# Earlier prefetch of the input blocks on the sync engine's load queue in a sorted-expert FFN, with the matching start of the per-expert load loop

A Trainium2 kernel in raw Bass, reviewed for correctness before it was run.

## The reference

~~~python
import numpy as np
import jax
import jax.numpy as jnp
def _softmax(x, axis=-1):
    return jax.nn.softmax(x, axis=axis)
def _gelu(x):
    return jax.nn.gelu(x, approximate=True)
def _silu(x):
    return jax.nn.silu(x)
def _sigmoid(x):
    return jax.nn.sigmoid(x)
def _layernorm(x, axis=-1, eps=1e-05):
    m = jnp.mean(x, axis=axis, keepdims=True)
    v = jnp.var(x, axis=axis, keepdims=True)
    return (x - m) / jnp.sqrt(v + eps)
def _scatter_add(tgt, idx, src, axis=0):
    return tgt.at[idx].add(src)
def _segment_sum(src, seg, n):
    return jax.ops.segment_sum(src, seg, n)
kernel_name = 'mk_cond_seq_d1_seqx_r4_e78fef'
def setup_inputs(seed: int=0):
    np.random.seed(seed)
    _w = jnp.asarray
    def _rec_inputs():
        import jax
        import jax.numpy as jnp
        _rk = jax.random.key(seed)
        x = -0.0002928 + 1 * jax.random.normal(jax.random.fold_in(_rk, 1), (32, 64, 256), jnp.float32)
        _lenS = 64 - jax.random.randint(jax.random.fold_in(_rk, 7), (32,), 0, max(1, 64 // 4) + 1, jnp.int32)
        _lenS2 = 64 - jax.random.randint(jax.random.fold_in(_rk, 8), (32,), 0, max(1, 64 // 4) + 1, jnp.int32)
        itok_B_0_7 = jax.random.randint(jax.random.fold_in(_rk, 11), (32,), 0, 8, jnp.int32)
        return (x, itok_B_0_7)
    x, itok_B_0_7 = _rec_inputs()
    def _L0_cond_setup():
        import jax, jax.numpy as jnp
        import numpy as np
        E, H, I = (8, 256, 1024)
        B, S = (4, 256)
        LN_EPS = 1e-12
        key = jax.random.key(seed)
        ks = jax.random.split(key, 8)
        x = jax.random.normal(ks[0], (B, S, H), dtype=jnp.float32)
        expert_idx = jax.random.randint(ks[1], (B,), 0, E, dtype=jnp.int64)
        Wi = jax.random.normal(ks[2], (E, H, I), dtype=jnp.float32) * 0.02
        bi = jnp.zeros((E, I), dtype=jnp.float32)
        Wo = jax.random.normal(ks[3], (E, I, H), dtype=jnp.float32) * 0.02
        bo = jnp.zeros((E, H), dtype=jnp.float32)
        gamma = jnp.ones((E, H), dtype=jnp.float32)
        beta = jnp.zeros((E, H), dtype=jnp.float32)
        return {'input_tensor': x, 'expert_idx': expert_idx, 'Wi': Wi, 'bi': bi, 'Wo': Wo, 'bo': bo, 'gamma': gamma, 'beta': beta}
    _L0_cond_all = _L0_cond_setup()
    _L0_cond_in = {k: v for k, v in _L0_cond_all.items() if k in ('Wi', 'bi', 'Wo', 'bo', 'gamma', 'beta')}
    del _L0_cond_all
    return {'x': x, 'itok_B_0_7': itok_B_0_7, 'L0_cond_Wi': _L0_cond_in['Wi'], 'L0_cond_bi': _L0_cond_in['bi'], 'L0_cond_Wo': _L0_cond_in['Wo'], 'L0_cond_bo': _L0_cond_in['bo'], 'L0_cond_gamma': _L0_cond_in['gamma'], 'L0_cond_beta': _L0_cond_in['beta']}
def reference(x, itok_B_0_7, L0_cond_Wi, L0_cond_bi, L0_cond_Wo, L0_cond_bo, L0_cond_gamma, L0_cond_beta):
    import jax
    import jax.numpy as jnp
    def _L0_cond_ref(input_tensor, expert_idx, Wi, bi, Wo, bo, gamma, beta):
        import jax, jax.numpy as jnp
        import numpy as np
        E, H, I = (8, 256, 1024)
        B, S = (4, 256)
        LN_EPS = 1e-12
        Wi_b = Wi[expert_idx]
        bi_b = bi[expert_idx]
        Wo_b = Wo[expert_idx]
        bo_b = bo[expert_idx]
        g_b = gamma[expert_idx]
        be_b = beta[expert_idx]
        h = jax.nn.gelu(jnp.einsum('bsh,bhi->bsi', input_tensor, Wi_b) + bi_b[:, None, :], approximate=False)
        o = jnp.einsum('bsi,bih->bsh', h, Wo_b) + bo_b[:, None, :]
        r = o + input_tensor
        mu = jnp.mean(r, axis=-1, keepdims=True)
        var = jnp.mean(jnp.square(r - mu), axis=-1, keepdims=True)
        y = (r - mu) * jax.lax.rsqrt(var + LN_EPS)
        return y * g_b[:, None, :] + be_b[:, None, :]
    x = _L0_cond_ref(x, itok_B_0_7, L0_cond_Wi, L0_cond_bi, L0_cond_Wo, L0_cond_bo, L0_cond_gamma, L0_cond_beta)
    return x
_drawn_inputs = setup_inputs
def setup_inputs(seed=0):
    import zlib
    import numpy as np
    out = dict(_drawn_inputs(seed))
    spreads = {'L0_cond_bi': (0.0, 0.1),
     'L0_cond_bo': (0.0, 0.1),
     'L0_cond_gamma': (1.0, 0.2),
     'L0_cond_beta': (0.0, 0.1)}
    factors = {}
    for name, (base, spread) in spreads.items():
        noise = np.random.default_rng([zlib.crc32(name.encode()), seed]).standard_normal(out[name].shape)
        drawn = base * np.exp(spread * noise) if base else spread * noise
        out[name] = jnp.asarray(drawn.astype(out[name].dtype))
    for name, factor in factors.items():
        out[name] = (out[name] * factor).astype(out[name].dtype)
    return out
~~~

## The kernel before

This version passed the check below.

~~~python
from contextlib import ExitStack
import concourse.bass as bass
from concourse import mybir
FP32 = mybir.dt.float32
I32 = mybir.dt.int32
ALU = mybir.AluOpType
ACT = mybir.ActivationFunctionType
P = 128
LN_EPS = 1e-12
def expert_ffn(nc, x, idx, Wi, bi, Wo, bo, gamma, beta, out):
    B, S, H = x.shape
    E, _, I = Wi.shape
    PAIR = P // S
    HC, IC = H // P, I // P
    MAX_BLOCKS = (B + E) // PAIR
    TILES = MAX_BLOCKS + 2
    SLOTS_X = TILES * PAIR
    LN_STEPS = 4
    assert PAIR == 2
    T_SRC, T_VALID, T_EXPERT, T_BEGIN, T_END = 0, SLOTS_X, 2 * SLOTS_X, 3 * SLOTS_X, 3 * SLOTS_X + E
    T_ALL = 3 * SLOTS_X + 2 * E
    ctx = ExitStack()
    with ctx:
        def sb(name, shape, dt=FP32):
            return ctx.enter_context(nc.sbuf_tensor(name, shape, dt))
        def pb(name, shape, dt=FP32):
            return ctx.enter_context(nc.psum_tensor(name, shape, dt))
        def sem(name):
            return ctx.enter_context(nc.semaphore(name))
        wi = sb("wi", [P, E, HC, I])
        wo = sb("wo", [P, E, IC, H])
        x_in = sb("x_in", [P, 2, H])
        xs = sb("xs", [P, TILES + 1, H])
        xT = sb("xT", [P, 2, HC, P])
        h = sb("h", [P, IC, P])
        biT = sb("biT", [P, E * IC])
        bi_rows = sb("bi_rows", [E * IC, P])
        bo_bc = sb("bo_bc", [P, E, H])
        gamma_bc = sb("gamma_bc", [P, E, H])
        beta_bc = sb("beta_bc", [P, E, H])
        ident = sb("ident", [P, P])
        r = sb("r", [P, H])
        centred = sb("centred", [P, H])
        stats = sb("stats", [P, 6])
        meanvar = sb("meanvar", [P, 2])
        var_eps = sb("var_eps", [P, 1])
        minus_half = sb("minus_half", [P, 1])
        rstd = sb("rstd", [P, 1])
        scratch = sb("scratch", [P, 1])
        idx_i = sb("idx_i", [B, 1], I32)
        idx_f = sb("idx_f", [B, 1])
        expert_iota = sb("expert_iota", [B, E])
        slot_iota = sb("slot_iota", [B, SLOTS_X])
        sample_iota = sb("sample_iota", [B, 1])
        before = sb("before", [B, B])
        ones = sb("ones", [B, B])
        onehot = sb("onehot", [B, E])
        pairs_i = sb("pairs_i", [B, E], I32)
        halved_i = sb("halved_i", [B, E], I32)
        nblocks = sb("nblocks", [B, E])
        ends = sb("ends", [B, 2 * E])
        place = sb("place", [B, E])
        placed = sb("placed", [B, E])
        slot_of = sb("slot_of", [B, 1])
        perm = sb("perm", [B, SLOTS_X])
        table = sb("table", [1, T_ALL], I32)
        preact = pb("preact", [P, IC // 2, 512])
        sums = pb("sums", [P, 512])[:, 0:H]
        xT_ps = pb("xT_ps", [P, 512])
        tab_ps = pb("tab_ps", [P, 512])
        def xs_row(n):
            return xs[:, bass.ds(n, 1), :].rearrange("p o h -> p (o h)")
        def preact_chunk(c):
            return preact[:, c // 2, (c % 2) * P:(c % 2 + 1) * P]
        idx_loaded = sem("idx_loaded")
        bi_loaded = sem("bi_loaded")
        bo_loaded = sem("bo_loaded")
        rows_loaded = sem("rows_loaded")
        wi_loaded = [sem(f"wi_loaded{e}") for e in range(E)]
        wo_loaded = [sem(f"wo_loaded{e}") for e in range(E)]
        x_loaded = sem("x_loaded")
        x_loaded_1 = sem("x_loaded_1")
        const_step = sem("const_step")
        sort_step = sem("sort_step")
        ranked = sem("ranked")
        permuted = sem("permuted")
        table_ready = sem("table_ready")
        biT_ps_ready = sem("biT_ps_ready")
        biT_ready = sem("biT_ready")
        xT_ps_ready = sem("xT_ps_ready")
        xT_ready = sem("xT_ready")
        preact_ready = sem("preact_ready")
        gelu_done = sem("gelu_done")
        h_used = sem("h_used")
        x_biased = sem("x_biased")
        sums_free = sem("sums_free")
        ln_step = sem("ln_step")
        var_ready = sem("var_ready")
        rstd_ready = sem("rstd_ready")
        y_ready = sem("y_ready")
        stored = sem("stored")
        block = ctx.enter_context(nc.Block())
        def load_wi(eng, e):
            eng.dma_start(wi[:, e, :, :], Wi[e, :, :].rearrange("(k p) n -> p k n", p=P)).then_inc(wi_loaded[e], 16)
        def load_wo(eng, e):
            eng.dma_start(wo[:, e, :, :], Wo[e, :, :].rearrange("(c p) n -> p c n", p=P)).then_inc(wo_loaded[e], 16)
        def load_rows(eng, dst, src, done):
            eng.dma_start(dst[:, :, :].rearrange("p e h -> p (e h)"),
                          src.rearrange("e h -> (e h)").partition_broadcast(P)).then_inc(done, 16)
        def in_buffer(t):
            return int(isinstance(t, int) and t == 1)
        def entry(eng, at, hi, lo=0):
            return eng.value_load(table[0:1, bass.ds(at, 1)], min_val=lo, max_val=hi)
        def all_blocks(eng):
            return entry(eng, T_END + E - 1, MAX_BLOCKS, B // PAIR)
        @block.sync
        def _(sp):
            sp.dma_start(idx_i[:, :], idx.rearrange("(b o) -> b o", o=1)).then_inc(idx_loaded, 16)
            sp.dma_start(bi_rows[:, :], bi.rearrange("e (c p) -> (e c) p", p=P)).then_inc(bi_loaded, 16)
            sp.wait_ge(table_ready, 1)
            def load_block(t):
                b0 = entry(sp, PAIR * t, B - 1)
                b1 = entry(sp, PAIR * t + 1, B - 1)
                if not isinstance(t, int):
                    sp.wait_ge(x_biased, t)
                elif t == 2:
                    sp.wait_ge(x_biased, 1)
                for half, b in enumerate((b0, b1)):
                    sp.dma_start(x_in[half * S:(half + 1) * S, in_buffer(t), :],
                                 x[bass.ds(b, 1), :, :].rearrange("o s h -> (o s) h")).then_inc(x_loaded_1 if in_buffer(t) else x_loaded, 16)
            load_block(0)
            load_block(1)
            load_wo(sp, 0)
            load_block(2)
            load_rows(sp, gamma_bc, gamma, rows_loaded)
            load_rows(sp, beta_bc, beta, rows_loaded)
            for e in range(E):
                if e + 1 < E:
                    load_wi(sp, e + 1)
                    load_wo(sp, e + 1)
                begin = entry(sp, T_BEGIN + e, MAX_BLOCKS)
                first = sp.snap(begin + (begin < 1))
                end = entry(sp, T_END + e, MAX_BLOCKS)
                with sp.If(first < end):
                    with sp.Fori(first + 2, end + 2) as t:
                        load_block(t)
                    sp.nop()
                with sp.Else():
                    sp.nop()
        @block.gpsimd
        def _(pool):
            nc.gpsimd.iota(expert_iota[:, :], [[1, E]], base=0, channel_multiplier=0,
                           allow_small_or_imprecise_dtypes=True).then_inc(const_step, 1)
            nc.gpsimd.iota(slot_iota[:, :], [[1, SLOTS_X]], base=0, channel_multiplier=0,
                           allow_small_or_imprecise_dtypes=True).then_inc(const_step, 1)
            nc.gpsimd.iota(sample_iota[:, :], [[0, 1]], base=0, channel_multiplier=1,
                           allow_small_or_imprecise_dtypes=True).then_inc(const_step, 1)
            nc.gpsimd.memset(ones[:, :], 1.0).then_inc(const_step, 1)
            nc.gpsimd.memset(ident[:, :], 0.0).then_inc(const_step, 1)
            nc.gpsimd.memset(minus_half[:, :], -0.5).then_inc(const_step, 1)
            pool.wait_ge(const_step, 6)
            nc.gpsimd.affine_select(out=before[:, :], in_=ones[:, :], compare_op=ALU.is_gt, fill=0.0, base=0,
                                    pattern=[[1, B]], channel_multiplier=-1).then_inc(const_step, 1)
            nc.gpsimd.affine_select(out=ident[:, :], in_=ident[:, :], compare_op=ALU.not_equal, fill=1.0, base=0,
                                    pattern=[[-1, P]], channel_multiplier=1).then_inc(const_step, 1)
            pool.wait_ge(table_ready, 1)
            blocks = all_blocks(pool)
            with pool.Fori(0, blocks) as j:
                pool.wait_ge(var_ready, j + 1)
                nc.gpsimd.tensor_tensor(rstd[:, :], var_eps[:, :], minus_half[:, :], ALU.pow).then_inc(rstd_ready, 1)
                pool.wait_ge(y_ready, j + 1)
                b0 = entry(pool, j * PAIR, B - 1)
                pool.dma_start(out[bass.ds(b0, 1), :, :].rearrange("o s h -> (o s) h"),
                               xs_row(j + 1)[0:S, :]).then_inc(stored, 16)
                b1 = entry(pool, j * PAIR + 1, B - 1)
                valid = entry(pool, j * PAIR + (T_VALID + 1), 1)
                with pool.If(valid > 0):
                    pool.dma_start(out[bass.ds(b1, 1), :, :].rearrange("o s h -> (o s) h"),
                                   xs_row(j + 1)[S:P, :]).then_inc(stored, 16)
                with pool.Else():
                    pool.nop()
            pool.wait_ge(stored, 16 * B)
        @block.scalar
        def _(act):
            load_wi(act, 0)
            load_rows(act, bo_bc, bo, bo_loaded)
            act.sem_inc(gelu_done, IC)
            act.sem_inc(h_used, IC)
            act.wait_ge(const_step, 8)
            nc.scalar.activation(scratch[:, :], minus_half[:, :], ACT.Gelu)
            act.wait_ge(table_ready, 1)
            act.wait_ge(biT_ready, 1)
            blocks = all_blocks(act)
            with act.Fori(0, blocks) as j:
                e = entry(act, j * PAIR + T_EXPERT, E - 1)
                for c in range(IC):
                    if c % 2 == 0:
                        act.wait_ge(preact_ready, j * IC + (c + 2))
                    act.wait_ge(h_used, j * IC + (c + 1))
                    nc.scalar.activation(h[:, c, :], preact_chunk(c), ACT.Gelu,
                                         bias=biT[:, bass.ds(e * IC + c, 1)]).then_inc(gelu_done, 1)
        @block.vector
        def _(dve):
            steps = [0]
            def chain(ins):
                steps[0] += 1
                ins.then_inc(sort_step, 1)
                dve.wait_ge(sort_step, steps[0])
            dve.wait_ge(idx_loaded, 16)
            dve.wait_ge(const_step, 8)
            chain(nc.vector.tensor_copy(idx_f[:, :], idx_i[:, :]))
            chain(nc.vector.tensor_scalar(onehot[:, :], expert_iota[:, :], idx_f[:, 0:1], None, ALU.is_equal))
            dve.wait_ge(ranked, 1)
            chain(nc.vector.tensor_scalar(pairs_i[:, :], tab_ps[0:B, E:2 * E], float(PAIR - 1), None, ALU.add))
            chain(nc.vector.tensor_scalar(halved_i[:, :], pairs_i[:, :], 1, None, ALU.logical_shift_right))
            chain(nc.vector.tensor_copy(nblocks[:, :], halved_i[:, :]))
            chain(nc.vector.tensor_tensor_scan(ends[:, E:2 * E], ones[:, 0:E], nblocks[:, :], 0.0, ALU.mult, ALU.add))
            chain(nc.vector.tensor_tensor(ends[:, 0:E], ends[:, E:2 * E], nblocks[:, :], ALU.subtract))
            chain(nc.vector.scalar_tensor_tensor(place[:, :], ends[:, 0:E], float(PAIR), tab_ps[0:B, 0:E],
                                                 ALU.mult, ALU.add))
            chain(nc.vector.tensor_tensor(placed[:, :], place[:, :], onehot[:, :], ALU.mult))
            chain(nc.vector.reduce_sum(slot_of[:, :], placed[:, :], mybir.AxisListType.X))
            chain(nc.vector.tensor_scalar(perm[:, :], slot_iota[:, :], slot_of[:, 0:1], None, ALU.is_equal))
            dve.wait_ge(permuted, 1)
            chain(nc.vector.tensor_copy(table[0:1, T_BEGIN:T_ALL], ends[0:1, :]))
            nc.vector.tensor_copy(table[0:1, 0:T_BEGIN], tab_ps[0:1, 2 * E:2 * E + 3 * SLOTS_X]).then_inc(table_ready, 1)
            dve.wait_ge(table_ready, 1)
            dve.wait_ge(biT_ps_ready, 1)
            nc.vector.tensor_copy(biT[:, :], tab_ps[:, 256:256 + E * IC]).then_inc(biT_ready, 1)
            def take_xT(t):
                dve.wait_ge(xT_ps_ready, t + 1)
                nc.vector.tensor_copy(xT[:, bass.ds(t % 2, 1), :, :].rearrange("p o k n -> p (o k n)"),
                                      xT_ps[:, 0:H]).then_inc(xT_ready, 1)
                e = entry(dve, t * PAIR + T_EXPERT, E - 1)
                nc.vector.tensor_tensor(xs_row(t + 1), x_in[:, in_buffer(t), :], bo_bc[:, bass.ds(e, 1), :].rearrange("p o h -> p (o h)"),
                                        ALU.add).then_inc(x_biased, 1)
            def layer_norm(n):
                e = entry(dve, n * PAIR + (T_EXPERT - PAIR), E - 1)
                dve.wait_ge(x_biased, n)
                dve.wait_ge(h_used, n * IC + IC)
                row = xs_row(n)
                nc.vector.tensor_tensor(r[:, :], sums, row, ALU.add).then_inc(sums_free, 1)
                dve.wait_ge(sums_free, n + 1)
                nc.vector.bn_stats(stats[:, :], r[:, :]).then_inc(ln_step, 1)
                dve.wait_ge(ln_step, n * LN_STEPS + 1)
                dve.sem_inc(ln_step, 1)
                nc.vector.bn_aggr(meanvar[:, :], stats[:, :]).then_inc(ln_step, 1)
                dve.wait_ge(ln_step, n * LN_STEPS + 3)
                nc.vector.tensor_scalar(var_eps[:, :], meanvar[:, 1:2], LN_EPS, None, ALU.add).then_inc(var_ready, 1)
                nc.vector.scalar_tensor_tensor(centred[:, :], r[:, :], meanvar[:, 0:1],
                                               gamma_bc[:, bass.ds(e, 1), :].rearrange("p o h -> p (o h)"),
                                               ALU.subtract, ALU.mult).then_inc(ln_step, 1)
                dve.wait_ge(ln_step, n * LN_STEPS + 4)
                dve.wait_ge(rstd_ready, n)
                nc.vector.scalar_tensor_tensor(row, centred[:, :], rstd[:, 0:1],
                                               beta_bc[:, bass.ds(e, 1), :].rearrange("p o h -> p (o h)"),
                                               ALU.mult, ALU.add).then_inc(y_ready, 1)
            dve.sem_inc(sums_free, 1)
            dve.sem_inc(ln_step, LN_STEPS)
            dve.wait_ge(bo_loaded, 16)
            blocks = all_blocks(dve)
            take_xT(0)
            take_xT(1)
            dve.wait_ge(rows_loaded, 16 * 2)
            with dve.Fori(0, blocks) as j:
                take_xT(j + 2)
                with dve.If(j > 0):
                    layer_norm(j)
                with dve.Else():
                    dve.nop()
            layer_norm(blocks)
        @block.tensor
        def _(pe):
            pe.wait_ge(const_step, 8)
            pe.wait_ge(sort_step, 2)
            nc.tensor.matmul(tab_ps[0:B, 0:E], before[:, :], onehot[:, :], start=True, stop=True)
            nc.tensor.matmul(tab_ps[0:B, E:2 * E], ones[:, :], onehot[:, :], start=True, stop=True).then_inc(ranked, 1)
            pe.wait_ge(sort_step, 11)
            for n, column in enumerate((sample_iota, ones, idx_f)):
                at = 2 * E + n * SLOTS_X
                last = nc.tensor.matmul(tab_ps[0:1, at:at + SLOTS_X], column[:, 0:1], perm[:, :], start=True, stop=True)
            last.then_inc(permuted, 1)
            pe.wait_ge(bi_loaded, 16)
            pe.wait_ge(table_ready, 1)
            nc.tensor.transpose(tab_ps[:, 256:256 + E * IC], bi_rows[:, :],
                                ident[0:E * IC, 0:E * IC]).then_inc(biT_ps_ready, 1)
            def transpose_x(t):
                if isinstance(t, int):
                    pe.wait_ge(x_loaded_1 if t else x_loaded, 16 * PAIR)
                else:
                    pe.wait_ge(x_loaded, t * (16 * PAIR))
                if not isinstance(t, int) or t > 0:
                    pe.wait_ge(xT_ready, t)
                for k in range(HC):
                    last = nc.tensor.transpose(xT_ps[:, k * P:(k + 1) * P],
                                               x_in[:, in_buffer(t), k * P:(k + 1) * P], ident[:, :])
                last.then_inc(xT_ps_ready, 1)
            def first_product(j, e):
                pe.wait_ge(xT_ready, j + 1)
                for c in range(IC):
                    if c % 2 == 0:
                        pe.wait_ge(gelu_done, j * IC + (c + 2))
                    for k in range(HC):
                        last = nc.tensor.matmul(preact_chunk(c), wi[:, e, k, c * P:(c + 1) * P],
                                                xT[:, bass.ds(j % 2, 1), k, :].rearrange("p o n -> p (o n)"),
                                                start=(k == 0), stop=(k == HC - 1))
                    last.then_inc(preact_ready, 1)
            def second_product(n):
                pe.wait_ge(sums_free, n)
                e = entry(pe, n * PAIR + (T_EXPERT - PAIR), E - 1)
                for c in range(IC):
                    pe.wait_ge(gelu_done, n * IC + (c + 1))
                    nc.tensor.matmul(sums, h[:, c, :],
                                     wo[:, bass.ds(e, 1), c, :].rearrange("p o n -> p (o n)"),
                                     start=(c == 0), stop=(c == IC - 1)).then_inc(h_used, 1)
            transpose_x(0)
            transpose_x(1)
            for e in range(E):
                begin = entry(pe, T_BEGIN + e, MAX_BLOCKS)
                end = entry(pe, T_END + e, MAX_BLOCKS)
                with pe.If(begin < end):
                    pe.wait_ge(wi_loaded[e], 16)
                    with pe.Fori(begin, end) as j:
                        first_product(j, e)
                        transpose_x(j + 2)
                        pe.wait_ge(wo_loaded[e], 16)
                        with pe.If(j > 0):
                            second_product(j)
                        with pe.Else():
                            pe.nop()
                    pe.nop()
                with pe.Else():
                    pe.nop()
            second_product(all_blocks(pe))
INPUTS = ["x", "itok_B_0_7", "L0_cond_Wi", "L0_cond_bi", "L0_cond_Wo", "L0_cond_bo", "L0_cond_gamma", "L0_cond_beta"]
def kernel(**inputs):
    import numpy as np
    import concourse.bacc as bacc
    from concourse.bass_utils import run_bass_kernel_spmd
    nc = bacc.Bacc("TRN2", target_bir_lowering=False, num_devices=1)
    arrays, args = {}, []
    for name in INPUTS:
        a = np.ascontiguousarray(inputs[name])
        arrays[name + "_dram"] = a
        args.append(nc.dram_tensor(name + "_dram", a.shape, mybir.dt.from_np(a.dtype), kind="ExternalInput").ap())
    y = nc.dram_tensor("y_dram", inputs["x"].shape, FP32, kind="ExternalOutput").ap()
    expert_ffn(nc, *args, y)
    result = run_bass_kernel_spmd(nc, [arrays], core_ids=[0])
    return result.results[0]["y_dram"]
~~~

## The change

The kernel sorts 32 samples by expert into pairs of 64 rows, then runs each 128-row block through the FFN and the layer norm of its expert. The change issues the load of block 3 in the prologue, between the gamma and beta broadcasts, so that it no longer queues behind the next expert's weight loads. The prologue wait is extended to static blocks above 2, so the shared x buffer is refilled only after its previous block has been consumed. The per-expert loop on the sync engine now starts at block 4, through `first = sp.snap(begin + (begin < 1) + (begin < 2))`.

~~~diff
--- before.py
+++ after.py
@@ -122,25 +122,26 @@
                 b0 = entry(sp, PAIR * t, B - 1)
                 b1 = entry(sp, PAIR * t + 1, B - 1)
                 if not isinstance(t, int):
                     sp.wait_ge(x_biased, t)
-                elif t == 2:
-                    sp.wait_ge(x_biased, 1)
+                elif t > 1:
+                    sp.wait_ge(x_biased, 1 if t == 2 else t)
                 for half, b in enumerate((b0, b1)):
                     sp.dma_start(x_in[half * S:(half + 1) * S, in_buffer(t), :],
                                  x[bass.ds(b, 1), :, :].rearrange("o s h -> (o s) h")).then_inc(x_loaded_1 if in_buffer(t) else x_loaded, 16)
             load_block(0)
             load_block(1)
             load_wo(sp, 0)
             load_block(2)
             load_rows(sp, gamma_bc, gamma, rows_loaded)
+            load_block(3)
             load_rows(sp, beta_bc, beta, rows_loaded)
             for e in range(E):
                 if e + 1 < E:
                     load_wi(sp, e + 1)
                     load_wo(sp, e + 1)
                 begin = entry(sp, T_BEGIN + e, MAX_BLOCKS)
-                first = sp.snap(begin + (begin < 1))
+                first = sp.snap(begin + (begin < 1) + (begin < 2))
                 end = entry(sp, T_END + e, MAX_BLOCKS)
                 with sp.If(first < end):
                     with sp.Fori(first + 2, end + 2) as t:
                         load_block(t)
~~~

## The check

The check is the build for the chip, then a run in the instruction-level simulator with its race detector on. The run must end, and the outputs must be finite and agree with the reference within bounds. The ways it can end:

A. it passes
B. a data race: two accesses to the same memory (SBUF, PSUM or DRAM) that nothing orders, a PSUM bank conflict among them
C. a semaphore race: a wait that different increments can meet, or an increment or clear that is not ordered with a wait and can change what the wait sees
D. deadlock or hang: instructions wait on each other for ever, whether the build finds the cycle, the simulator stops, or the run times out
E. NaN or inf turns up in an output or on the way
F. wrong values: finite, but they differ from the reference by more than the check allows
G. a read of memory that was never written or still holds another tile's data, or an access out of bounds
H. the build refuses the kernel: no space, an operand or instruction that the hardware rules do not allow, or a check of the builder such as low-precision accumulation
I. the chip stops the program with an error

## The review, before the run

Sizes: B=32, E=8, PAIR=2, MAX_BLOCKS=20, TILES=22, SLOTS_X=44. There are 16 to 20 blocks, so blocks 2 and 3 always exist.

**Loop start, safe.** Blocks 0 to 3 are now static, so the loop must begin at t=4.
- begin=0 gives first=2, begin=1 gives 2, and begin≥2 gives begin.
- With `Fori(first + 2, end + 2)`, every t from 4 to blocks+1 is loaded exactly once.
- An empty expert, or one ending at 1 or 2, fails `first < end` and is skipped. Ranges such as 0→1→3 also work.
- The largest t is 21, so the highest index entry is 43, inside the table.

**Buffer and count of `x_in`, safe.** `in_buffer(3)` is 0, and `x_loaded` counts blocks 0, 2, 3 and so on. After blocks 0, 2 and 3 it is 96, which matches `pe.wait_ge(x_loaded, t * (16 * PAIR))` at t=3. The overwrite of buffer 0 by block 3 must follow the read of block 2. `x_biased`≥3 is the increment of `take_xT(2)`, which itself follows the transposes of block 2 through `xT_ps_ready`. The value 3 is therefore the right one for this hazard.

**Order of waits on the sync queue, the least trusted place.** Its program is now:
1. Blocks 0 and 1, wo[0], then block 2 after `x_biased`≥1.
2. `load_rows(sp, gamma_bc, gamma, rows_loaded)`, which takes `rows_loaded` to 16.
3. `load_block(3)`, which executes `sp.wait_ge(x_biased, 3)`.
4. `load_rows(sp, beta_bc, beta, rows_loaded)`, which takes `rows_loaded` to 32.

The only incrementer of `x_biased` is `take_xT` on the vector engine, whose order is `take_xT(0)`, `take_xT(1)`, `dve.wait_ge(rows_loaded, 16 * 2)`, and only then `Fori` with `take_xT(j + 2)`.

When the vector engine reaches that wait, `x_biased` is 2. It needs `rows_loaded`=32, but only gamma's 16 can arrive. Beta is behind the sync engine's wait for 3, and that third increment is behind the vector engine's wait for beta. No other engine increments either semaphore, so the cycle closes whatever the data or DMA timing.

In the old order both row loads came before any wait above 1. The first wait for 3 was inside the expert loop, after beta had been issued.

**Other engines at that point.** With expert 0 non-empty, PE can run `first_product(0)` and the transposes of block 2, because `x_loaded` is 64 and `xT_ready` is 2. If expert 0 holds at least two blocks, PE also runs `first_product(1)` and stops in `transpose_x(3)`, waiting for `x_loaded`≥96. Otherwise it stops at a later expert's weights, which the stalled sync queue has not issued. ScalarE waits for `preact_ready`. GpSimd waits for `var_ready`, since no `layer_norm` has run. Nothing can release the pair.

**Could another fault show first?**
- `idx_loaded`, `bi_loaded`, `sort_step`, `ranked`, `permuted` and `table_ready` are unchanged and complete before the stall.
- Blocks 0 and 1 use separate semaphores and buffers. Block 2 still waits for `x_biased`≥1.
- `rows_loaded` is awaited only at its full sum of 32, so its two DMAs cannot be confused.
- PSUM bank use, shapes, dtypes and numerics are untouched.
- The snapped expression only adds a second comparison of the kind already built, so a build refusal is unlikely.
- No output is stored before the stall.

**Repair.** Issue `load_block(3)` after the beta load. Alternatively, move the `rows_loaded` wait behind `take_xT(2)`, just before the first `layer_norm`.

Chances: A 2%, B 1%, C 1%, D 94%, E 0%, F 0%, G 1%, H 1%, I 0%.
Forecast: D.

## The result

The version deadlocked.

~~~text
DeadlockException: Deadlock detected!
simulate(): machine quiescent with 6 timeline(s) still parked — deadlock:
  core 0 I-1179: parked on SemWait { wait: SyncWait { sync_type: semaphore, id: 103, ant_name: Some("rows_loaded"), wait_mode: sem_ge_imm, wait_value: Some(32), wait_reg: None }, receive_overhead_ns: 11 }
  core 0 I-1450: parked on SemWait { wait: SyncWait { sync_type: semaphore, id: 120, ant_name: Some("x_loaded"), wait_mode: sem_ge_reg, wait_value: None, wait_reg: Some("PE_tmp_1447") }, receive_overhead_ns: 12 }
  core 0 I-2975: parked on SemWait { wait: SyncWait { sync_type: semaphore, id: 134, ant_name: Some("x_biased"), wait_mode: sem_ge_imm, wait_value: Some(3), wait_reg: None }, receive_overhead_ns: 0 }
  core 0 I-3067: parked on DeviceAcquire { device: Engine { engine: Pool, component: WAIT_STAGE }, role: OTHER, parts: DeviceParts { mask: 65535, mode: 0 } }
  core 0 I-3079: parked on SemWait { wait: SyncWait { sync_type: semaphore, id: 133, ant_name: Some("h_used"), wait_mode: sem_ge_reg, wait_value: None, wait_reg: Some("Activation_tmp_1012") }, receive_overhead_ns: 4 }
  core 0 I-889: parked on SemWait { wait: SyncWait { sync_type: semaphore, id: 137, ant_name: Some("var_ready"), wait_mode: sem_ge_reg, wait_value: None, wait_reg: Some("Pool_tmp_886") }, receive_overhead_ns: 35 }
  Core 0: DVE waits for SP, SP waits for DVE.
  The program has branches, so an instruction said to be still to come may never run.
  Core 0: DVE is stuck at I-1179 (RegisterMove, just after kernel.py:236): rows_loaded (Sem103) is 16 and must be >= 32. SP I-171 (DMACopy, kernel.py:108) would add 16, but comes 4 instructions after I-2975, where SP is stuck.
  Core 0: SP is stuck at I-2975 (FusedRegOps, just before kernel.py:129): x_biased (Sem134) is 2 and must be >= 3. DVE I-1214 (TensorTensor, kernel.py:236) would add 1, but comes 10 instructions after I-1179, where DVE is stuck.
  Core 0: PL is stuck at I-889 (TensorTensor, kernel.py:171): var_ready (Sem137) is 0 and must be >= 1. DVE I-1273 (TensorScalarPtr, kernel.py:250) would add 1, but comes 25 instructions after I-1179, where DVE is stuck; 1 more instruction would add to it.
  Core 0: ACT is stuck at I-3079 (FusedRegOps, just before kernel.py:201): h_used (Sem133) is 8 and must be >= 9. PE I-1483 (Matmult, kernel.py:314) would add 1, but comes 10 instructions after I-1450, where PE is stuck; 71 more instructions would add to it.
[cut]
~~~

## The repair

A later version passed the same check. Against the failing version:

~~~diff
--- before.py
+++ after.py
@@ -247,6 +247,7 @@
                 dve.sem_inc(ln_step, 1)
                 nc.vector.bn_aggr(meanvar[:, :], stats[:, :]).then_inc(ln_step, 1)
                 dve.wait_ge(ln_step, n * LN_STEPS + 3)
+                dve.wait_ge(rows_loaded, 16 * 2)
                 nc.vector.tensor_scalar(var_eps[:, :], meanvar[:, 1:2], LN_EPS, None, ALU.add).then_inc(var_ready, 1)
                 nc.vector.scalar_tensor_tensor(centred[:, :], r[:, :], meanvar[:, 0:1],
                                                gamma_bc[:, bass.ds(e, 1), :].rearrange("p o h -> p (o h)"),
@@ -262,7 +263,6 @@
             blocks = all_blocks(dve)
             take_xT(0)
             take_xT(1)
-            dve.wait_ge(rows_loaded, 16 * 2)
             with dve.Fori(0, blocks) as j:
                 take_xT(j + 2)
                 with dve.If(j > 0):
~~~

## Which parts matter

Each of these was run through the same check:

- only the part of the repair at lines 250 to 250 (from `nc.vector.tensor_scalar(var_eps[:, :], meanvar[:, 1:2], LN_EPS, None, `) of the failing version: deadlocked, as before
- only the part of the repair at lines 265 to 265 (from `dve.wait_ge(rows_loaded, 16 * 2)`) of the failing version: failed with a data race ("RaceCondition: Single-core race (core 0) / READ(beta_bc) without proper synchronization with prior op WRITE(beta_bc) that updates rows_loaded to 32, but this READ only waited on rows_loaded >= 16. The prior op is SDMA packets on HWDGE queue of SP (qSPDynamicHW) engines 0,1,2,3,4,5,6,7,8,9,10,11,12,13,14,15 (#12 on engine 0). / Prior Instruction I-171 :  SP DMACopy out=[dt.float32@beta_bc_set:[[2048, 128], [1, 2048]]] in=[dt.float32@L0_cond_beta_dram_set:[[0, 128], [1, 2048]]] queue=qSPDynamicHW mode=Copy oob_is_err=True cce_op=AluOpType.bypass single_pac")

## Why

**The fault.** The sync engine's code order after the change is: gamma load, `load_block(3)`, beta load. For t=3, `load_block` executes `sp.wait_ge(x_biased, 1 if t == 2 else t)`, which waits for 3. The beta load is behind that wait.

The vector engine's code order is `take_xT(0)`, `take_xT(1)`, `dve.wait_ge(rows_loaded, 16 * 2)`, then the `Fori` whose trip j=0 starts with `take_xT(2)`. Only `take_xT` increments `x_biased`, once per call, so the vector engine reaches its `rows_loaded` wait with `x_biased` at 2. Only the gamma and beta loads increment `rows_loaded`, 16 each, so the sync engine reaches its `x_biased` wait having issued 16 of the 32.

The increment that each of the two engines lacks comes after the wait in which the other is stuck. The tool prints these numbers: `rows_loaded (Sem103) is 16 and must be >= 32`, with the beta copy I-171 "4 instructions after I-2975", and `x_biased (Sem134) is 2 and must be >= 3`, with the vector add I-1214 "10 instructions after I-1179". No data or timing enters into it.

The other parked engines are downstream. GpSimd waits for `var_ready` 1, since no `layer_norm` has run. ScalarE waits for `h_used` 9. Its wait is for `j * IC + (c + 1)` with IC=8 and c at most 7, so this is j=1, c=0, past its `preact_ready` wait. The tensor engine had therefore begun `first_product(1)`. The `x_loaded` wait where it is parked fits `transpose_x(3)`, which needs 96 when blocks 0 and 2 give 64.

Before the change both row loads were issued ahead of the first wait for 3, so the early vector wait did no harm.

**The repair.** It deletes the vector wait before the loop and adds the same wait inside `layer_norm`, before the reads of `gamma_bc` and `beta_bc`. Now `take_xT(2)` runs in trip j=0 and brings `x_biased` to 3. The sync engine then issues block 3 and beta. The first `layer_norm` call is in trip j=1, after `take_xT(3)`, and its wait for 32 can be met. Later calls find the semaphore already at 32, since nothing lowers it.

The runs of parts show that both halves are needed:
- The added wait alone deadlocked as before, because the wait before the loop was still there.
- The deletion alone removed the deadlock but raced on `beta_bc`: the read "only waited on rows_loaded >= 16".

Together they are a cure: the cycle is gone and the row loads are still ordered before their readers.

**Not the cause.** The `sp.snap` line is left as it was by the repair. The wait value 3 is also kept. Blocks 2 and 3 share buffer 0 (`in_buffer` is 1 only for t=1), so lowering it would trade the deadlock for an overwrite (not run).

**Not settled.** With the deletion alone no line of the vector engine waits on `rows_loaded`, so the 16 credited to the read must come by another route, which the message does not name. Issuing `load_block(3)` after the beta load, and leaving the vector wait in place, should also break the cycle (not run).

## On a chip

A chip would hang as well: the page "Debugging Trainium Hangs" of the Trainium skill lists an unsatisfiable set of semaphore waits as a cause of hangs. Its page "DMA: Bandwidth & Descriptors" says that a DMA's semaphore wait takes place on the issuing sequencer before dispatch, so the beta load behind the sync engine's stuck wait would never be issued. No chip run is shown.

## The review in hindsight

The forecast of D was right, and it named the cycle the tool reported. The deciding step was to write out the sync engine's program as a numbered list and set it beside the vector engine's order, with both counts: "When the vector engine reaches that wait, `x_biased` is 2. It needs `rows_loaded`=32, but only gamma's 16 can arrive." The check that no other engine increments either semaphore closed the case.

The second of its proposed repairs, the `rows_loaded` wait moved behind `take_xT(2)` before the first `layer_norm`, is close to the one that passed.

One detail was wrong. "ScalarE waits for `preact_ready`" was stated without a condition, while the run shows `h_used` 8 against 9. The review's own branch for an expert 0 with two or more blocks lets the tensor engine run `first_product(1)`. ScalarE then passes `act.wait_ge(preact_ready, j * IC + (c + 2))` and stops at the next wait, because `second_product(1)` comes after `transpose_x(3)`. This did not touch the verdict.

## What to carry to other kernels

When a load with its own wait is moved earlier in an engine's queue, list every transfer now issued behind that wait and find who waits for each of them. If the engine that must satisfy the moved wait first waits for one of those transfers, and nothing else can meet either wait, the two hang; they do so for any data when no branch can skip either wait, as here. Moving the consumer's wait down towards the first real use breaks such a cycle if the increment that the other engine needs then comes ahead of the wait, but deleting it without putting it back before the reads turned this deadlock into a data race.
